# A change to a kernel

A Trainium2 kernel in raw Bass. Each change is traced through the code before it is run; then its result is given, and at the end why.

## The inputs

From the reference program:

~~~python
kernel_name = 'mk_xattn_ffn_d1_seqx_r4_9196b7'
~~~

The reference program's inputs, by name, type and shape:

~~~text
x: float32 [4, 512, 512]
ctx_1024: float32 [4, 512, 256]
L0_xattn_in_proj_w: float32 [512, 256]
L0_xattn_conv_w: float32 [512, 1, 4]
L0_xattn_conv_b: float32 [512]
L0_xattn_x_proj_w: float32 [48, 512]
L0_xattn_dt_proj_w: float32 [512, 16]
L0_xattn_dt_proj_b: float32 [512]
L0_xattn_A_log: float32 [512, 16]
L0_xattn_D: float32 [512]
L0_ffn_gate_w: float32 [16, 512]
L0_ffn_w_gate_up: float32 [16, 512, 704]
L0_ffn_w_down: float32 [16, 352, 512]
L0_ffn_shared_gate_up: float32 [512, 1408]
L0_ffn_shared_down: float32 [704, 512]
~~~

## The kernel

This version passes the check below. Parts that the changes do not touch are left out, as marked.

~~~python
import concourse.bass as bass
from concourse import mybir
from contextlib import ExitStack
F32 = mybir.dt.float32
I32 = mybir.dt.int32
U32 = mybir.dt.uint32
F32R = mybir.dt.float32r
ALU = mybir.AluOpType
ACT = mybir.ActivationFunctionType
AX = mybir.AxisListType
P = 128
B, L = 4, 512
DM, H = 256, 512
DT, NE = H // P, 16
NS, RK = 16, 16
NX = RK + 1 + 2 * NS
I = 352
IT = [(0, 128), (128, 128), (256, 96)]
KH = H // P
T = B * L
NT = T // P
TB = L // P
K = 2
UNITS = T * K // P + NE - 1
SPARE = 2 * P
EPS = 1e-5
GRP = 4
NG = NS // GRP
STEPS = DT * NS
RING_H, RING_G, RING_P = 3, 6, 2
POOL_N = (1, 5, 9, 13)
DVE_N = tuple(n for n in range(NS) if n not in POOL_N)
ORDER = (0, 2, 3, 1, 4, 6, 7, 5, 8, 10, 11, 9, 12, 14, 15, 13)
NV, NP = len(DVE_N), len(POOL_N)
SKIP_AT, DU_AT = 8, 2
EXPS_AT, SOFT_AT, LOGS_AT, GAP_AT, CLEAR_AT = (3, 4, 5, 6), (5, 6, 7, 8), 8, (10, 11, 12, 13), 10
RSTD_AFTER = 1
BEYOND = 2240
SWISH_AFTER = 1
SPLIT = 10
PE_AT = (1, 1, 2, 4, 4, 4, 4, 5, 5, 5, 6, 8, 8, 8, 8, 9, 10)
LATE_AT = (0, 0, 0, 0, 1, 2, 3, 4, 5, 6, 6, 6, 6, 6, 6, 6, 6)
XN_TURN_AT = (12, 9)
GATE_AT, HT_AT, XN_AT, XNT_AT = 9, 4, (14, 10), (15, 15)
TAKE_AT, LOGITS_AT, GATED_AT, HIDDEN_AT, STATS_AT, ADD_AT = 2, 5, 4, (12, 15), (8, 1), 15
def last_in_bank(k):
    if k >= RING_H:
        return k - RING_H
    return max(m for m in range(STEPS) if m % RING_H == k) - STEPS
def by_vector(n):
    return sum(m < n for m in DVE_N)
def by_pool(n):
    return sum(m < n for m in POOL_N)
def program(nc, x, ctxT, inT, convw, convb, xpT, dtT, dtb, alog, dskip, gateT, wgu, wdn, sgu, sdn, out):
    bc_d = nc.dram_tensor("bc_scratch", [B, 2 * NS, L], F32, kind="Internal").ap()
    u_d = nc.dram_tensor("u_scratch", [B, P, DT, L], F32, kind="Internal").ap()
    dt_d = nc.dram_tensor("dt_scratch", [B, P, DT, L], F32, kind="Internal").ap()
    sz_d = nc.dram_tensor("silu_z_scratch", [B, P, DT, L], F32, kind="Internal").ap()
    x1_d = nc.dram_tensor("x1_scratch", [T, H], F32, kind="Internal").ap()
    xn_d = nc.dram_tensor("xn_scratch", [T + SPARE, H], F32, kind="Internal").ap()
    def batch_rows(t, b):
        return t[bass.ds(b * L, L), :].rearrange("(t p) h -> p t h", p=P)
    with ExitStack() as stack:
        def sb(name, shape, dt=F32):
            return stack.enter_context(nc.sbuf_tensor(name, shape, dt))
        def sem(name):
            return stack.enter_context(nc.semaphore(name))
        bank = [stack.enter_context(nc.psum_tensor(f"bank{i}", [P, 512], F32)) for i in range(8)]
        XIN, XDB, DTP = bank[0:2], bank[2], bank[4:8]
        SZT = ((bank[3], bank[3], bank[2], bank[3]), (bank[3], bank[2], bank[3], bank[2]))
        HS, Y, GU, YO, TP = bank[0:3], bank[3], bank[4:6], bank[6], bank[7]
        G, U = GU
        LG = YO[:, 0:NE]
        RANK, TOT, TABLE = bank[0], bank[3], bank[7]
        TX, TH, ROUNDED = bank[3], bank[7], bank[0:3]
# ... lines 76 to 90 left out
        halves = sb("halves", [P, TB])
        pre = ExitStack()
        def psb(name, shape, dt=F32):
            return pre.enter_context(nc.sbuf_tensor(name, shape, dt))
        p_in = psb("p_in", [P, 2, H])
        p_ctx = [psb("p_ctx0", [P, 2, L])]
        p_acc = psb("p_acc", [P, DT, L])
        p_u = psb("p_u", [P, DT, L])
        p_sz = psb("p_sz", [P, TB, H])
        p_x = [psb("p_x0", [P, TB, H])]
# ... lines 101 to 103 left out
        p_e = psb("p_e", [P, DT, L])
# ... lines 105 to 108 left out
        p_mv = psb("p_mv", [P, TB, 2])
        p_ve = psb("p_ve", [P, TB])
        p_rs = psb("p_rs", [P, TB])
# ... lines 112 to 116 left out
        dbu = scan.enter_context(nc.sbuf_tensor("dbu", [P, NS, L], F32))
        gs = scan.enter_context(nc.sbuf_tensor("gs", [P, RING_G, L], F32))
# ... lines 119 to 133 left out
        f_nm = sb("f_nm", [P, TB])
# ... lines 135 to 141 left out
        def msb(name, shape, dt=F32):
            return slots.enter_context(nc.sbuf_tensor(name, shape, dt))
# ... lines 144 to 153 left out
        e_gu1 = raw.enter_context(nc.sbuf_tensor("e_gu1", [P, KH, 2 * I], F32))
# ... lines 155 to 192 left out
        bcs = both.enter_context(nc.sbuf_tensor("bcs", [P, 2, NS, L], F32))
# ... lines 194 to 208 left out
        names = """in_loaded conv_loaded const_loaded weights_loaded ctx_loaded z0_loaded z1_loaded consts_made tables_made
# ... lines 210 to 217 left out
            trash_stored rt_max rt_exp rt_mask rt_rank rt_oh rt_table tables_ready
            gu0_loaded gu1_loaded gate_split gu_split dn_loaded dn_split rounded_done lo_done xT_split e_taken hT_split gidx_ready w_copied
            gx0_loaded gx1_loaded ex_ready exT_copied eg_ready eu_ready esg_ready eh_ready ehT_ready ehT_copied
            ey_ready ey_taken scattered tstat_done route_step idx_step waits_passed""".split()
        s = {n: sem(n) for n in names}
        (in_loaded, conv_loaded, const_loaded, weights_loaded, ctx_loaded, z0_loaded, z1_loaded, consts_made, tables_made,
         xin_ready, acc_ready, conv_done, u_ready, u_stored, xd_ready, xd_copied, bc_stored,
# ... lines 225 to 246 left out
        at = names.index("ex_ready")
        (ex_ready, exT_copied, eg_ready, eu_ready, esg_ready, eh_ready, ehT_ready, ehT_copied,
         ey_ready, ey_taken, scattered, tstat_done, route_step, idx_step, waits_passed) = [s[n] for n in names[at:at + 15]]
        block = stack.enter_context(nc.Block())
        def held(eng):
            eng.sem_inc(waits_passed)
        def from_one(eng, count):
            eng.sem_inc(count, 1)
        def wait(eng, sem_, count):
            if count > 0:
                eng.wait_ge(sem_, count)
        @block.sync
        def _(sp):
            for count in (out_stored, xn0_stored, xn1_stored):
                from_one(sp, count)
            def load_ctx(b):
                wait(sp, xin_ready, (b - 1) * DT)
                sp.dma_start(p_ctx[b % 2][:], ctxT[b:b + 1].rearrange("a (t p) l -> p (a t) l", p=P)).then_inc(ctx_loaded, 16)
            def load_x(b):
                wait(sp, z_turned, (b - 1) * TB)
                sp.dma_start(p_x[b % 2][:], batch_rows(x, b)).then_inc(z_loaded[b % 2], 16)
            def dt_store(b):
                sp.wait_ge(dt_ready, b * DT + DT)
                sp.dma_start(dt_d[b:b + 1].rearrange("a p t l -> p (a t) l"), p_dt[:]).then_inc(dt_stored, 16)
            def sz_store(b):
                sp.wait_ge(sz_ready, b * TB + TB)
                sp.dma_start(sz_d[b:b + 1].rearrange("a p t l -> p (a t) l"), p_sz[:]).then_inc(sz_stored, 16)
            def u_store(b):
                sp.wait_ge(u_ready, b * DT + DT)
                sp.dma_start(u_d[b:b + 1].rearrange("a p t l -> p (a t) l"), p_u[:]).then_inc(u_stored, 16)
            def bc_store(b):
                sp.wait_ge(xd_copied, b + 1)
                sp.dma_start(bc_d[b:b + 1].rearrange("a n l -> (a n) l"), p_xd[RK + 1:NX, :]).then_inc(bc_stored, 16)
            def load_bc(b, g, which):
                dst, row, done = ((Bs, 0, b_loaded), (Cs, NS, c_loaded))[which]
                src = bc_d[bass.ds(b, 1), row + g * GRP:row + (g + 1) * GRP, :].rearrange("a n l -> a (n l)")
                sp.dma_start(dst[:, g * GRP:(g + 1) * GRP, :].rearrange("p n l -> p (n l)"),
                             src.to_broadcast([P, GRP * L])).then_inc(done[g], 16)
            def load_dtu(b, q):
                par = q % 2
                sp.dma_start(m_dt[:, par, :], dt_d[bass.ds(b, 1), :, q, :].rearrange("a p l -> p (a l)")).then_inc(d_loaded[par], 16)
                sp.dma_start(m_u[:, par, :], u_d[bass.ds(b, 1), :, q, :].rearrange("a p l -> p (a l)")).then_inc(u_loaded[par], 16)
            def load_xsz(b, q):
                par = q % 2
                sp.dma_start(m_x[:, par], batch_rows(x, b)[:, :, q * P:(q + 1) * P]).then_inc(x_loaded[par], 16)
                sp.dma_start(m_szT[:, par, :], sz_d[bass.ds(b, 1), :, q, :].rearrange("a p l -> p (a l)")).then_inc(s_loaded[par], 16)
            for dst, src in ((c_conv[:], convw), (c_convb[:], convb)):
                sp.dma_start(dst, src).then_inc(conv_loaded, 16)
            sp.dma_start(p_in[:], inT.rearrange("(t p) n -> p t n", p=P)).then_inc(in_loaded, 16)
            load_ctx(0)
            sp.dma_start(p_x[0][:], batch_rows(x, 0)).then_inc(z_loaded[0], 16)
            xp_rows = xpT.rearrange("(t p) n -> p t n", p=P)
            for dst, src in ((p_xp[:, :, 0:RK], xp_rows[:, :, 0:RK]), (p_xp[:, :, RK + 1:NX], xp_rows[:, :, RK:RK + 2 * NS]),
# ... lines 300 to 303 left out
            load_ctx(1)
            sp.dma_start(p_x[1][:], batch_rows(x, 1)).then_inc(z_loaded[1], 16)
            sp.wait_ge(ctx_loaded, 32)
            load_ctx(2)
# ... lines 308 to 320 left out
            load_bc(0, 1, 0)
            load_bc(0, 2, 0)
            u_store(2)
            dt_store(1)
            bc_store(2)
            sz_store(2)
            load_bc(0, 3, 0)
            load_bc(0, 0, 1)
            load_dtu(0, 0)
            load_dtu(0, 1)
            load_bc(0, 1, 1)
            dt_store(2)
            sz_store(3)
            u_store(3)
            sp.wait_ge(z_turned, B * TB)
            sp.wait_ge(sz_stored, 16)
            load_xsz(0, 0)
# ... lines 338 to 349 left out
            def xt_load(j, jb):
                sp.wait_ge(x1_stored, jb * 16 * DT + 16 * DT)
                sp.dma_start(xt[:, j[1], :], x1_d[bass.ds(j[0] * P, P), :]).then_inc(xt_loaded[j[1]], 16)
            def xn_store(j):
                sp.wait_ge(xn_ready, j[0] + 1)
                sp.dma_start(xn_d[bass.ds(j[0] * P + SPARE, P), :], f_xn[:, j[1] % 2, :]).then_inc(xn_stored[j[1] % 2], 16)
            def out_store(f):
                sp.wait_ge(down_added, 1 + f[0] + 1)
                sp.dma_start(out[bass.ds(f[0] * P, P), :], xt[:, (f[1] + 2) % 4, :]).then_inc(out_stored, 16)
            def slot(b, q, rows, last=False):
                i = b * DT + q
                later = not (isinstance(b, int) and b == 0 and q == 0)
                more = later and not (last and q == DT - 1)
                nb, nq = (b, q + 1) if q < DT - 1 else (b + 1, 0)
                new_bc = q == DT - 1 and not last
                j = ((b - 1) * DT + q, q)
                if more:
                    sp.wait_ge(exp_done, i * NS)
                    sp.wait_ge(w_ready, i)
                    sp.wait_ge(du_ready, i)
                    held(sp)
                    load_dtu(nb, nq)
                if new_bc:
                    for g in range(NG):
                        sp.wait_ge(dbu_ready, i * NG + g + 1)
                        load_bc(b + 1, g, 0)
                if later:
                    x1_store(*((b, q - 1) if q else (b - 1, DT - 1)), i - 1)
                if more:
                    sp.wait_ge(x1_stored, i * 16)
                    held(sp)
                    load_xsz(nb, nq)
                if rows:
                    sp.wait_ge(out_stored, 1 + j[0] * 16)
                    held(sp)
                    if q == 0:
                        xt_load(j, b - 1)
                    if q < TB - 1:
                        xt_load((j[0] + 1, q + 1), b - 1)
                if new_bc:
                    for g in range(NG):
                        sp.wait_ge(g_ready, i * NV + by_vector(g * GRP + GRP))
                        sp.wait_ge(gp_ready, i * NP + by_pool(g * GRP + GRP))
                        load_bc(b + 1, g, 1)
                        if rows and g == 2:
                            out_store(j)
                            xn_store(j)
                elif rows:
                    out_store(j)
                    xn_store(j)
# ... lines 400 to 414 left out
            def load_gu(e, ring):
                sp.dma_start(e_gu[ring][:], wgu[bass.ds(e, 1)].rearrange("a (t p) n -> p (a t) n", p=P)).then_inc(gu_loaded[ring], 16)
            def load_dn(e):
                sp.dma_start(e_dn[:, 0:2, :], wdn[bass.ds(e, 1), 0:2 * P, :].rearrange("a (t p) n -> p (a t) n", p=P)).then_inc(dn_loaded, 16)
                sp.dma_start(e_dn[0:IT[2][1], 2, :], wdn[bass.ds(e, 1), 2 * P:I, :].rearrange("a p n -> (a p) n")).then_inc(dn_loaded, 16)
            x1_store(B - 1, DT - 1, B * DT - 1)
            first = NT - TB
            sp.wait_ge(out_stored, 1 + first * 16)
            for q in range(2):
                xt_load((first + q, q), B - 1)
            sp.wait_ge(ymm_done, B * STEPS)
            load_gu(0, 0)
            load_dn(0)
            out_store((first, 0))
            sp.wait_ge(out_stored, 1 + (first + 1) * 16)
            xt_load((first + 2, 2), B - 1)
            xn_store((first, 0))
            out_store((first + 1, 1))
            sp.wait_ge(out_stored, 1 + (first + 2) * 16)
            xt_load((NT - 1, TB - 1), B - 1)
            for q in range(1, TB):
                xn_store((first + q, q))
            for f in range(first + 2, NT + 1):
                out_store((f, f % TB))
# ... lines 439 to 456 left out
        def _(pe):
            mm = nc.tensor.matmul
            for count in (xnT_ready, hT_ready, down_ready, eu_ready, ey_ready):
                from_one(pe, count)
            pe.wait_ge(in_loaded, 16)
            def x_in(b, q):
                if q == 0:
                    pe.wait_ge(ctx_loaded, b * 16 + 16)
                wait(pe, conv_done, b * DT + q - 1)
                for t in range(2):
                    last = mm(XIN[q % 2][:], p_in[:, t, q * P:(q + 1) * P], p_ctx[b % 2][:, t, :], start=t == 0, stop=t == 1)
                last.then_inc(xin_ready, 1)
            def z_turn(b, q):
                pe.wait_ge(z_norm, b * TB + q + 1)
                final = b == B - 1
                if q == 0:
                    wait(pe, sz_ready, b * TB)
                elif q == (1 if final else 2):
                    pe.wait_ge(xd_copied, b + (not final))
                else:
                    pe.wait_ge(sz_ready, b * TB + ((0, 1, 0, 2), (0, 0, 1, 2))[final][q])
                for t in range(TB):
                    last = nc.tensor.transpose(SZT[final][q][:, t * P:(t + 1) * P], p_x[b % 2][:, q, t * P:(t + 1) * P], ident[:])
                last.then_inc(z_turned, 1)
            def x_dbl(b):
                wait(pe, sz_ready, b * TB + TB * (b == B - 1))
                for q in range(DT):
                    pe.wait_ge(u_ready, b * DT + q + 1)
                    last = mm(XDB[0:NX, :], p_xp[:, q, :], p_u[:, q, :], start=q == 0, stop=q == DT - 1)
                last.then_inc(xd_ready, 1)
            def dt_in(b, q):
                pe.wait_ge(xd_copied, b + 1)
                wait(pe, dt_ready, (b - 1) * DT + q + 1)
                mm(DTP[q][:], p_dtw[:, q * P:(q + 1) * P], p_xd[0:RK + 1, :], start=True, stop=True).then_inc(dtp_ready, 1)
            for q in range(DT):
                x_in(0, q)
            x_in(1, 0)
            x_in(1, 1)
            pe.wait_ge(consts_made, 7)
            pe.wait_ge(const_loaded, 16 * 7)
            for b in range(B - 1):
                z_turn(b, 0)
                x_dbl(b)
                z_turn(b, 1)
                x_in(b + 1, 2)
                dt_in(b, 0)
                z_turn(b, 2)
                z_turn(b, 3)
                dt_in(b, 1)
                x_in(b + 1, 3)
                dt_in(b, 2)
                dt_in(b, 3)
                if b < B - 2:
                    x_in(b + 2, 0)
                    x_in(b + 2, 1)
            for q in range(TB):
                z_turn(B - 1, q)
            x_dbl(B - 1)
            for q in range(DT):
                dt_in(B - 1, q)
            def add_turned(tile, first, final):
                for t in range(TB):
                    last = mm(Y[:, t * P:(t + 1) * P], tile[:, t * P:(t + 1) * P], ident[:], is_transpose=True,
# ... lines 520 to 587 left out
            def slot(b, q, rows):
                i = b * DT + q
                late, early = [], []
                if rows:
                    f = ((b - 1) * DT + q, q)
                    late = shared(f, f[0] + 1, residual=True)[SPLIT:]
                    early = shared((f[0] + 1, (q + 1) % TB), f[0] + 1)[:SPLIT]
                elif q == DT - 1:
                    early = shared((0, 0), 0)[:SPLIT]
                if rows:
                    router(f, f[0], f[0])
                for piece in early[0:PE_AT[0]] + late[0:LATE_AT[0]]:
                    piece()
                for n in range(NS):
                    y_sum(b, q, n)
                    for piece in early[PE_AT[n]:PE_AT[n + 1]] + late[LATE_AT[n]:LATE_AT[n + 1]]:
                        piece()
                    if rows and n == XN_TURN_AT[q > 0]:
                        xn_turn(f, i)
# ... lines 607 to 615 left out
            def whole(f, routed):
                for piece in shared(f, routed):
                    piece()
# ... lines 619 to 647 left out
            def expert_of(k):
                e = pe.value_load(t_expi[0:1, bass.ds(k, 1)], min_val=0, max_val=NE - 1)
                return e, e % 2
# ... lines 651 to 714 left out
        def _(act):
# ... lines 716 to 719 left out
            def conv_first(b, q):
                act.wait_ge(xin_ready, b * DT + q + 1)
                f(p_acc[:, q, :], XIN[q % 2][:], ACT.Identity, scale=c_conv[:, q, 3:4], bias=c_convb[:, q:q + 1]).then_inc(acc_ready, 1)
            def conv_again(b, q):
                act.wait_ge(u_ready, (b - 1) * DT + q + 1)
                conv_first(b, q)
            def silu_u(b):
                wait(act, u_stored, b * 16)
                for q in range(DT):
                    act.wait_ge(conv_done, b * DT + q + 1)
                    f(p_u[:, q, :], p_acc[:, q, :], ACT.Silu).then_inc(u_ready, 1)
            def silu_z(b, q):
                if q == 0:
                    wait(act, sz_stored, b * 16)
                act.wait_ge(z_turned, b * TB + q + 1)
                f(p_sz[:, q, :], SZT[b == B - 1][q][:], ACT.Silu).then_inc(sz_ready, 1)
            def xd_copy(b):
                act.wait_ge(xd_ready, b + 1)
                wait(act, bc_stored, b * 16)
                f(p_xd[:], XDB[0:NX, :], ACT.Identity, bias=ident[0:NX, RK:RK + 1]).then_inc(xd_copied, 1)
            def exps(b, q):
                act.wait_ge(dtp_ready, b * DT + q + 1)
                wait(act, gap_ready, (b - 1) * DT + q + 1)
                f(p_e[:, q, :], DTP[q][:], ACT.Abs).then_inc(abs_done, 1)
                act.wait_ge(abs_done, b * DT + q + 1)
                f(p_e[:, q, :], p_e[:, q, :], ACT.Exp, scale=-1.0).then_inc(e_ready, 1)
            def logs(b):
                for q in range(DT):
                    act.wait_ge(wm_ready, b * DT + q + 1)
                    f(p_e[:, q, :], DTP[q][:], ACT.Ln, bias=1.0).then_inc(ln_ready, 1)
            for q in range(DT):
                conv_first(0, q)
            for b in range(B - 1):
                silu_u(b)
                conv_again(b + 1, 0)
                conv_again(b + 1, 1)
                silu_z(b, 0)
                xd_copy(b)
                silu_z(b, 1)
                conv_again(b + 1, 2)
                silu_z(b, 2)
                silu_z(b, 3)
                if b == 0:
                    act.wait_ge(const_loaded, 16 * 7)
                    f(c_a[:], c_alog[:], ACT.Exp).then_inc(a_exp, 1)
                exps(b, 0)
                conv_again(b + 1, 3)
                for q in range(1, DT):
                    exps(b, q)
                logs(b)
            for q in range(TB):
                silu_z(B - 1, q)
            silu_u(B - 1)
            act.wait_ge(a_ready, 1)
            def decay(b, q, n):
                k = q * NS + n
                if not (isinstance(b, int) and b == 0 and k < RING_H):
                    m = last_in_bank(k)
                    if m % NS in POOL_N:
                        act.wait_ge(scan_done, b * STEPS + m + 1)
                    else:
                        act.wait_ge(g_ready, (b * DT + m // NS) * NV + by_vector(m % NS) + 1)
                if isinstance(b, int) and b == 0 and k == 2:
                    act.wait_ge(xd_copied, B)
                if n == 0:
                    act.wait_ge(d_loaded[q % 2], b * 32 + (q // 2) * 16 + 16)
                f(HS[k % RING_H][:], m_dt[:, q % 2, :], ACT.Exp, scale=c_a[:, q, n:n + 1]).then_inc(exp_done, 1)
# ... lines 787 to 792 left out
            def gate(fx, c):
                act.wait_ge(gate_ready, 2 * fx[0] + c + 1)
                act.wait_ge(h_ready, 1 + 2 * fx[0])
                f(f_sg[:, c, :], GU[c][:, 0:I], ACT.Tanh, scale=0.5)
                f(f_g[:, c, :], GU[c][:, 0:I], ACT.Copy, scale=0.5).then_inc(sg_ready, 1)
                act.wait_ge(sg_ready, 2 * fx[0] + c + 1)
                f(f_sg[:, c, :], f_sg[:, c, :], ACT.Identity, bias=1.0).then_inc(raised, 1)
            def hT_copy(fx, c):
                act.wait_ge(hT_ready, 1 + 2 * fx[0] + c + 1)
                act.wait_ge(down_ready, 1 + fx[0])
                f(f_hT[:, c, 0:2, :], GU[c][:, 0:2 * P].rearrange("p (t j) -> p t j", t=2), ACT.Copy)
                f(f_hT[0:96, c, 2, :], GU[c][0:96, 2 * P:3 * P], ACT.Copy).then_inc(hT_copied, 1)
            def xn(j, stored):
                act.wait_ge(norm_ready, j[0] + 1)
                act.wait_ge(xn_stored[j[1] % 2], 1 + stored)
                act.wait_ge(xnT_ready, 1 + j[0] - (isinstance(j[0], int) and j[0] > 0))
                f(f_xn[:, j[1] % 2, :], xt[:, j[1], :], ACT.Identity, scale=f_rs[:, j[1]:j[1] + 1], bias=f_nm[:, j[1]:j[1] + 1]).then_inc(xn_ready, 1)
# ... lines 810 to 813 left out
            def lg_copy(fx):
                act.wait_ge(lg_ready, fx[0] + 1)
                f(logits[:, bass.ds(fx[0], 1), :].rearrange("p a e -> p (a e)"), LG, ACT.Copy).then_inc(lg_copied, 1)
            def row_out(fx):
                act.wait_ge(down_ready, 1 + fx[0] + 1)
                f(xt[:, (fx[1] + 2) % 4, :], YO[:], ACT.Copy).then_inc(down_added, 1)
            def slot(b, q, rows):
                j = ((b - 1) * DT + q, q)
                first = isinstance(b, int) and b == 0 and q == 0
                for n in range(NS):
                    decay(b, q, n)
                    if first and n == 1:
                        xd_copy(B - 1)
                    if first and n in EXPS_AT:
                        exps(B - 1, EXPS_AT.index(n))
                    if first and n == LOGS_AT:
                        logs(B - 1)
                    if rows and n == ADD_AT:
                        row_out(j)
                    if rows and n == LOGITS_AT:
                        lg_copy(j)
                    if n == DU_AT:
                        skip(b, q)
                    if rows and n == HT_AT:
                        hT_copy(j, 0)
                        hT_copy(j, 1)
                    if n == GATE_AT:
                        for c in range(2):
                            if rows:
                                gate((j[0] + 1, (q + 1) % TB), c)
                            elif q == DT - 1:
                                gate((0, 0), c)
                    if rows and n == XN_AT[q > 0]:
                        xn(j, ((b - 1) * 2 + q // 2) * 16)
                    if rows and n == XNT_AT[q > 0]:
                        xnT_copy(j, j[0])
# ... lines 850 to 863 left out
            def xn_of(q):
                xn((first + q, q), ((first + q) // 2) * 16)
            def xnT_of(q):
                xnT_copy((first + q, q), first + q - 1)
# ... lines 868 to 939 left out
        def _(pool):
# ... lines 941 to 950 left out
            g.affine_select(out=upper[:], in_=upper[:], compare_op=ALU.is_gt, fill=0.0, base=0,
                            pattern=[[1, P]], channel_multiplier=-1).then_inc(consts_made, 1)
            g.iota(iota_row[:], [[1, P]], base=0, channel_multiplier=0, allow_small_or_imprecise_dtypes=True).then_inc(consts_made, 1)
            g.iota(part[:], [[0, 1]], base=0, channel_multiplier=1, allow_small_or_imprecise_dtypes=True).then_inc(tables_made, 1)
            pool.wait_ge(consts_made, 7)
            def normalise(b):
                pool.wait_ge(z_var, b + 1)
                g.tensor_tensor(p_rs[:], p_ve[:], halves[:], ALU.pow).then_inc(z_rstd, 1)
                pool.wait_ge(z_rstd, b + 1)
                for q in range(TB):
                    row = p_x[b % 2][:, q, :]
                    g.tensor_scalar(row, row, p_mv[:, q, 0:1], p_rs[:, q:q + 1], ALU.subtract, ALU.mult).then_inc(z_norm, 1)
            for b in range(B):
                normalise(b)
            def slot(b, q, rows):
                i = b * DT + q
                pool.wait_ge(u_loaded[q % 2], b * 32 + (q // 2) * 16 + 16)
                pool.wait_ge(d_loaded[q % 2], b * 32 + (q // 2) * 16 + 16)
                if not (isinstance(i, int) and i == 0):
                    pool.wait_ge(dbu_ready, i * NG)
                g.tensor_tensor(m_w[:, 0, :], m_u[:, q % 2, :], m_dt[:, q % 2, :], ALU.mult).then_inc(w_ready, 1)
                pool.wait_ge(w_ready, i + 1)
                for gr in range(NG):
                    if isinstance(i, int) and i == 0:
                        for done, count in (((xin_ready, B * DT),), ((u_ready, B * DT),), ((u_stored, 16 * B), (xd_ready, B)), ((sz_stored, 16 * B),))[gr]:
                            pool.wait_ge(done, count)
                    else:
                        times_c(*((b, q - 1) if q else (b - 1, DT - 1)), POOL_N[gr])
                    pool.wait_ge(b_loaded[gr], b * 16 + 16)
                    if not (isinstance(b, int) and i == 0):
                        pool.wait_ge(scan_done, (i - 1) * NS + gr * GRP + GRP)
                    part_ = dbu[:, gr * GRP:(gr + 1) * GRP, :]
                    w = m_w[:, 0:1, :].to_broadcast([P, GRP, L])
                    g.tensor_tensor(part_, Bs[:, gr * GRP:(gr + 1) * GRP, :], w, ALU.mult).then_inc(dbu_ready, 1)
                    if rows and gr == SWISH_AFTER:
                        swish(((b - 1) * DT + q, q))
                    if rows and q == 1 and gr == RSTD_AFTER:
                        rstd(((b - 1) * DT, 0))
                if rows and q:
                    rstd(((b - 1) * DT + q, q))
# ... lines 991 to 1075 left out
        def _(dve):
# ... lines 1077 to 1080 left out
            def z_stats(b):
                dve.wait_ge(z_loaded[b % 2], b // 2 * 16 + 16)
                for t in range(TB):
                    last = v.bn_stats(p_st[:, t, :], p_x[b % 2][:, t, :])
                last.then_inc(zstat_done, 1)
                dve.wait_ge(zstat_done, b * 2 + 1)
                wait(dve, z_norm, b * TB)
                for t in range(TB):
                    last = v.bn_aggr(p_mv[:, t, :], p_st[:, t, :])
                last.then_inc(zstat_done, 1)
                dve.wait_ge(zstat_done, b * 2 + 2)
                v.tensor_scalar(p_ve[:], p_mv[:, :, 0:2][:, :, 1], EPS, None, ALU.add).then_inc(z_var, 1)
            def taps(b, q):
                dve.wait_ge(acc_ready, b * DT + q + 1)
                for back in range(1, 4):
                    if back > 1:
                        dve.wait_ge(tap_done, (b * DT + q) * 2 + back - 1)
                    a = p_acc[:, q, back:L]
                    ins = v.scalar_tensor_tensor(a, XIN[q % 2][:, 0:L - back], c_conv[:, q, 3 - back:4 - back], a, ALU.mult, ALU.add)
                    ins.then_inc(tap_done if back < 3 else conv_done, 1)
            def soft(b, q):
                dve.wait_ge(e_ready, b * DT + q + 1)
                wait(dve, dt_stored, b * 16)
                v.scalar_tensor_tensor(p_dt[:, q, :], DTP[q][:], 0.0, p_e[:, q, :], ALU.max, ALU.add).then_inc(sum_ready, 1)
                dve.wait_ge(sum_ready, b * DT + q + 1)
                v.tensor_scalar(DTP[q][:], p_e[:, q, :], 1.0, 1.0, ALU.add, ALU.subtract).then_inc(wm_ready, 1)
            def gap(b, q):
                dve.wait_ge(ln_ready, b * DT + q + 1)
                v.tensor_tensor(DTP[q][:], p_e[:, q, :], DTP[q][:], ALU.subtract).then_inc(gap_ready, 1)
            def total(b, q):
                dve.wait_ge(gap_ready, b * DT + q + 1)
                v.scalar_tensor_tensor(p_dt[:, q, :], DTP[q][:], 0.0, p_dt[:, q, :], ALU.min, ALU.add).then_inc(dt_ready, 1)
            taps(0, 0)
            taps(0, 1)
            z_stats(0)
            taps(0, 2)
            taps(0, 3)
            z_stats(1)
            for b in range(B - 1):
                for q in range(3):
                    taps(b + 1, q)
                soft(b, 0)
                taps(b + 1, 3)
                for q in range(1, DT):
                    soft(b, q)
                if b == 0:
                    dve.wait_ge(a_exp, 1)
                    v.tensor_scalar(c_a[:], c_a[:], -1.0, None, ALU.mult).then_inc(a_ready, 1)
                if b + 2 < B:
                    z_stats(b + 2)
                for q in range(DT):
                    gap(b, q)
                for q in range(DT):
                    total(b, q)
            def scan(b, q, n):
                k = q * NS + n
                if n % GRP == 0:
                    dve.wait_ge(dbu_ready, (b * DT + q) * NG + n // GRP + 1)
                dve.wait_ge(exp_done, b * STEPS + k + 1)
                h = HS[k % RING_H][:]
                to = h
                if n in POOL_N:
                    i, at = b * DT + q, by_pool(n)
                    if not (isinstance(i, int) and i == 0 and at < RING_P):
                        dve.wait_ge(gp_ready, i * NP + at - RING_P + 1)
                    to = h_p[:, at % RING_P, :]
                v.tensor_tensor_scan(to, h, dbu[:, n, :], 0.0, ALU.mult, ALU.add).then_inc(scan_done, 1)
# ... lines 1148 to 1192 left out
            def slot(b, q, rows):
                i = b * DT + q
                later = not (isinstance(b, int) and b == 0 and q == 0)
                j = ((b - 1) * DT + q, q)
                for n in range(NS):
                    scan(b, q, n)
                    if isinstance(b, int) and b == 0:
                        if q == 0 and n in SOFT_AT:
                            soft(B - 1, SOFT_AT.index(n))
                        if q == 0 and n in GAP_AT:
                            gap(B - 1, GAP_AT.index(n))
                        if q == 0 and n - 1 in GAP_AT:
                            total(B - 1, GAP_AT.index(n - 1))
                        if q == 2 and n == CLEAR_AT:
                            clear()
                    if n and n - 1 in DVE_N:
                        times_c(b, q, n - 1)
                    if n == TAKE_AT and later:
                        take_y(*((b, i - 1, q - 1) if q else (b - 1, i - 1, DT - 1)), i - DT if rows else 0)
                    if n == GATED_AT and later:
                        gated(*((b, i - 1, q - 1) if q else (b - 1, i - 1, DT - 1)))
                    for c in range(2):
                        if n == HIDDEN_AT[c]:
                            if rows:
                                hidden((j[0] + 1, (q + 1) % TB), c)
                            elif q == DT - 1:
                                hidden((0, 0), c)
                    if rows:
                        if n == STATS_AT[q > 0]:
                            stats(j, b - 1)
                times_c(b, q, NS - 1)
# ... lines 1224 to 1235 left out
            PIECES = 2 * KH + 3
            def split(e, ring, end, stages=(0, 1, 2)):
                gate, up = [[(P, t, half * I, I) for t in range(KH)] for half in range(2)]
                dn = [(n, t, 0, H) for t, (r, n) in enumerate(IT)]
                for stage, at, raw, hi, lo, loaded, used, done, pieces in (
                        (0, 0, e_gu[ring], e_gu_hi, e_gu_lo, gu_loaded[ring], eu_ready, gate_split, gate),
                        (1, KH, e_gu[ring], e_gu_hi, e_gu_lo, gu_loaded[ring], eu_ready, gu_split, up),
                        (2, 2 * KH, e_dn, e_dn_hi, e_dn_lo, None, ey_ready, dn_split, dn)):
                    if stage not in stages:
                        continue
                    def rounded(j):
                        n, t, c, w = pieces[j]
                        if at + j > 2:
                            dve.wait_ge(lo_done, e * PIECES + at + j - 2)
                        v.tensor_copy(ROUNDED[(at + j) % 3][0:n, 0:w].bitcast(F32R), raw[0:n, t, c:c + w]).then_inc(rounded_done, 1)
                    def parts(j):
                        n, t, c, w = pieces[j]
                        hi_part = ROUNDED[(at + j) % 3]
                        dve.wait_ge(rounded_done, e * PIECES + at + j + 1)
                        v.tensor_copy(hi[0:n, ring, t, c:c + w], hi_part[0:n, 0:w].bitcast(F32R))
                        v.tensor_tensor(lo[0:n, ring, t, c:c + w], raw[0:n, t, c:c + w], hi_part[0:n, 0:w], ALU.subtract).then_inc(lo_done, 1)
                    if loaded is None:
                        dve.wait_ge(dn_loaded, (e + 1) * 32)
                    else:
                        dve.wait_ge(loaded, (e - ring) * 8 + 16)
                    rounded(0)
                    if end is not None:
                        dve.wait_ge(used, 1 + end)
                    for j in range(len(pieces)):
                        if j + 1 < len(pieces):
                            rounded(j + 1)
                        parts(j)
                    dve.wait_ge(lo_done, e * PIECES + at + len(pieces))
                    dve.sem_inc(done, 1)
# ... lines 1270 to 1370 left out
_INS = ["x", "ctxT", "inT", "convw", "convb", "xpT", "dtT", "dtb", "alog", "dskip", "gateT", "wgu", "wdn", "sgu", "sdn"]
def kernel(x, ctx_1024, L0_xattn_in_proj_w, L0_xattn_conv_w, L0_xattn_conv_b, L0_xattn_x_proj_w, L0_xattn_dt_proj_w,
# ... lines 1373 to 1377 left out
    def by_channel(a):
        a = np.asarray(a)
        return a.reshape(DT, P, -1).transpose(1, 0, 2)
# ... lines 1381 to 1391 left out
    for name in _INS:
        arrays[f"in_{name}"] = np.ascontiguousarray(data[name])
        args.append(nc.dram_tensor(f"in_{name}", list(data[name].shape), F32, kind="ExternalInput").ap())
    out = nc.dram_tensor("out_rows", [T + SPARE, H], F32, kind="ExternalOutput").ap()
# ... lines 1396 to 1399 left out
~~~

## The check

Each version is built for the chip and then run in the instruction-level simulator with its race detector on. The run must end, and the outputs must be finite and agree with the reference within bounds. A version can fail by a data race, a semaphore race, a deadlock, NaN or inf, wrong values, a read of memory that it has not written, or a refusal by the build. The simulator fills memory that was never written with NaN and refuses most reads of bytes that still belong to an earlier tile.

## Change 1, to the kernel above

~~~diff
--- before.py
+++ after.py
@@ -33,16 +33,17 @@
 ORDER = (0, 2, 3, 1, 4, 6, 7, 5, 8, 10, 11, 9, 12, 14, 15, 13)
 NV, NP = len(DVE_N), len(POOL_N)
 SKIP_AT, DU_AT = 8, 2
-EXPS_AT, SOFT_AT, LOGS_AT, GAP_AT, CLEAR_AT = (3, 4, 5, 6), (5, 6, 7, 8), 8, (10, 11, 12, 13), 10
+EXPS_AT, SOFT_AT, LOGS_AT, GAP_AT, CLEAR_AT = (3, 4, 5, 6), 7, 8, (11, 12, 13, 14), 10
 RSTD_AFTER = 1
 BEYOND = 2240
-SWISH_AFTER = 1
+SWISH_AFTER = 0
+BY_SCALAR = (1, 2)
 SPLIT = 10
-PE_AT = (1, 1, 2, 4, 4, 4, 4, 5, 5, 5, 6, 8, 8, 8, 8, 9, 10)
-LATE_AT = (0, 0, 0, 0, 1, 2, 3, 4, 5, 6, 6, 6, 6, 6, 6, 6, 6)
+PE_AT = (3, 3, 4, 4, 5, 5, 6, 6, 7, 7, 8, 8, 9, 9, 9, 10, 10)
+LATE_AT = (0, 0, 0, 1, 1, 2, 2, 3, 3, 5, 5, 6, 6, 6, 6, 6, 6)
 XN_TURN_AT = (12, 9)
-GATE_AT, HT_AT, XN_AT, XNT_AT = 9, 4, (14, 10), (15, 15)
-TAKE_AT, LOGITS_AT, GATED_AT, HIDDEN_AT, STATS_AT, ADD_AT = 2, 5, 4, (12, 15), (8, 1), 15
+GATE_AT, HT_AT, XN_AT, XNT_AT = (6, 8), 2, (14, 10), (15, 15)
+TAKE_AT, LOGITS_AT, GATED_AT, HIDDEN_AT, STATS_AT, ADD_AT = 2, 5, 4, (9, 13), (8, 1), 15
 def last_in_bank(k):
     if k >= RING_H:
         return k - RING_H
@@ -67,7 +68,7 @@
             return stack.enter_context(nc.semaphore(name))
         bank = [stack.enter_context(nc.psum_tensor(f"bank{i}", [P, 512], F32)) for i in range(8)]
         XIN, XDB, DTP = bank[0:2], bank[2], bank[4:8]
-        SZT = ((bank[3], bank[3], bank[2], bank[3]), (bank[3], bank[2], bank[3], bank[2]))
+        SZT = ((bank[3], bank[3], bank[2], bank[3]), (bank[3], bank[0], bank[1], bank[3]))
         HS, Y, GU, YO, TP = bank[0:3], bank[3], bank[4:6], bank[6], bank[7]
         G, U = GU
         LG = YO[:, 0:NE]
@@ -218,7 +219,7 @@
             trash_stored rt_max rt_exp rt_mask rt_rank rt_oh rt_table tables_ready
             gu0_loaded gu1_loaded gate_split gu_split dn_loaded dn_split rounded_done lo_done xT_split e_taken hT_split gidx_ready w_copied
             gx0_loaded gx1_loaded ex_ready exT_copied eg_ready eu_ready esg_ready eh_ready ehT_ready ehT_copied
-            ey_ready ey_taken scattered tstat_done route_step idx_step waits_passed""".split()
+            ey_ready ey_taken scattered tstat_done route_step idx_step waits_passed row_scaled norm_made in_rest""".split()
         s = {n: sem(n) for n in names}
         (in_loaded, conv_loaded, const_loaded, weights_loaded, ctx_loaded, z0_loaded, z1_loaded, consts_made, tables_made,
          xin_ready, acc_ready, conv_done, u_ready, u_stored, xd_ready, xd_copied, bc_stored,
@@ -247,6 +248,7 @@
         at = names.index("ex_ready")
         (ex_ready, exT_copied, eg_ready, eu_ready, esg_ready, eh_ready, ehT_ready, ehT_copied,
          ey_ready, ey_taken, scattered, tstat_done, route_step, idx_step, waits_passed) = [s[n] for n in names[at:at + 15]]
+        row_scaled, norm_made, in_rest = s["row_scaled"], s["norm_made"], s["in_rest"]
         block = stack.enter_context(nc.Block())
         def held(eng):
             eng.sem_inc(waits_passed)
@@ -290,10 +292,12 @@
                 par = q % 2
                 sp.dma_start(m_x[:, par], batch_rows(x, b)[:, :, q * P:(q + 1) * P]).then_inc(x_loaded[par], 16)
                 sp.dma_start(m_szT[:, par, :], sz_d[bass.ds(b, 1), :, q, :].rearrange("a p l -> p (a l)")).then_inc(s_loaded[par], 16)
+            in_rows = inT.rearrange("(t p) n -> p t n", p=P)
+            load_ctx(0)
+            sp.dma_start(p_in[:, :, 0:2 * P], in_rows[:, :, 0:2 * P]).then_inc(in_loaded, 16)
+            sp.dma_start(p_in[:, :, 2 * P:H], in_rows[:, :, 2 * P:H]).then_inc(in_rest, 16)
             for dst, src in ((c_conv[:], convw), (c_convb[:], convb)):
                 sp.dma_start(dst, src).then_inc(conv_loaded, 16)
-            sp.dma_start(p_in[:], inT.rearrange("(t p) n -> p t n", p=P)).then_inc(in_loaded, 16)
-            load_ctx(0)
             sp.dma_start(p_x[0][:], batch_rows(x, 0)).then_inc(z_loaded[0], 16)
             xp_rows = xpT.rearrange("(t p) n -> p t n", p=P)
             for dst, src in ((p_xp[:, :, 0:RK], xp_rows[:, :, 0:RK]), (p_xp[:, :, RK + 1:NX], xp_rows[:, :, RK:RK + 2 * NS]),
@@ -321,13 +325,13 @@
             load_bc(0, 1, 0)
             load_bc(0, 2, 0)
             u_store(2)
+            load_dtu(0, 0)
             dt_store(1)
             bc_store(2)
+            load_dtu(0, 1)
             sz_store(2)
+            load_bc(0, 0, 1)
             load_bc(0, 3, 0)
-            load_bc(0, 0, 1)
-            load_dtu(0, 0)
-            load_dtu(0, 1)
             load_bc(0, 1, 1)
             dt_store(2)
             sz_store(3)
@@ -422,16 +426,16 @@
             sp.wait_ge(out_stored, 1 + first * 16)
             for q in range(2):
                 xt_load((first + q, q), B - 1)
-            sp.wait_ge(ymm_done, B * STEPS)
-            load_gu(0, 0)
-            load_dn(0)
             out_store((first, 0))
             sp.wait_ge(out_stored, 1 + (first + 1) * 16)
             xt_load((first + 2, 2), B - 1)
+            sp.wait_ge(ymm_done, B * STEPS)
+            load_gu(0, 0)
             xn_store((first, 0))
             out_store((first + 1, 1))
             sp.wait_ge(out_stored, 1 + (first + 2) * 16)
             xt_load((NT - 1, TB - 1), B - 1)
+            load_dn(0)
             for q in range(1, TB):
                 xn_store((first + q, q))
             for f in range(first + 2, NT + 1):
@@ -462,25 +466,34 @@
             def x_in(b, q):
                 if q == 0:
                     pe.wait_ge(ctx_loaded, b * 16 + 16)
+                if b == 0 and q == 2:
+                    pe.wait_ge(in_rest, 16)
                 wait(pe, conv_done, b * DT + q - 1)
                 for t in range(2):
                     last = mm(XIN[q % 2][:], p_in[:, t, q * P:(q + 1) * P], p_ctx[b % 2][:, t, :], start=t == 0, stop=t == 1)
                 last.then_inc(xin_ready, 1)
             def z_turn(b, q):
-                pe.wait_ge(z_norm, b * TB + q + 1)
+                if b == 0 and q in BY_SCALAR:
+                    pe.wait_ge(row_scaled, BY_SCALAR.index(q) + 1)
+                else:
+                    pe.wait_ge(z_norm, b * TB + (q + 1 if b else 2 + q // 3 * 2))
                 final = b == B - 1
                 if q == 0:
                     wait(pe, sz_ready, b * TB)
-                elif q == (1 if final else 2):
-                    pe.wait_ge(xd_copied, b + (not final))
+                elif final and q < 3:
+                    pe.wait_ge(conv_done, b * DT + q + 2)
+                elif q == 2:
+                    pe.wait_ge(xd_copied, b + 1)
                 else:
-                    pe.wait_ge(sz_ready, b * TB + ((0, 1, 0, 2), (0, 0, 1, 2))[final][q])
+                    pe.wait_ge(sz_ready, b * TB + (1 if final else (0, 1, 0, 2)[q]))
                 for t in range(TB):
                     last = nc.tensor.transpose(SZT[final][q][:, t * P:(t + 1) * P], p_x[b % 2][:, q, t * P:(t + 1) * P], ident[:])
                 last.then_inc(z_turned, 1)
-            def x_dbl(b):
-                wait(pe, sz_ready, b * TB + TB * (b == B - 1))
+            def x_dbl(b, between=lambda: None):
+                wait(pe, sz_ready, b * TB)
                 for q in range(DT):
+                    if q == DT - 1:
+                        between()
                     pe.wait_ge(u_ready, b * DT + q + 1)
                     last = mm(XDB[0:NX, :], p_xp[:, q, :], p_u[:, q, :], start=q == 0, stop=q == DT - 1)
                 last.then_inc(xd_ready, 1)
@@ -491,24 +504,30 @@
             for q in range(DT):
                 x_in(0, q)
             x_in(1, 0)
-            x_in(1, 1)
             pe.wait_ge(consts_made, 7)
             pe.wait_ge(const_loaded, 16 * 7)
             for b in range(B - 1):
-                z_turn(b, 0)
-                x_dbl(b)
-                z_turn(b, 1)
+                if b:
+                    z_turn(b, 0)
+                x_dbl(b, between=lambda: z_turn(b, 1) if b else None)
+                if b:
+                    z_turn(b, 3)
+                x_in(b + 1, 1)
+                if b == 0:
+                    z_turn(b, 0)
+                dt_in(b, 0)
+                if b == 0:
+                    z_turn(b, 1)
+                z_turn(b, 2)
+                dt_in(b, 1)
+                dt_in(b, 2)
+                if b == 0:
+                    z_turn(b, 3)
+                dt_in(b, 3)
                 x_in(b + 1, 2)
-                dt_in(b, 0)
-                z_turn(b, 2)
-                z_turn(b, 3)
-                dt_in(b, 1)
                 x_in(b + 1, 3)
-                dt_in(b, 2)
-                dt_in(b, 3)
                 if b < B - 2:
                     x_in(b + 2, 0)
-                    x_in(b + 2, 1)
             for q in range(TB):
                 z_turn(B - 1, q)
             x_dbl(B - 1)
@@ -723,15 +742,15 @@
             def conv_again(b, q):
                 act.wait_ge(u_ready, (b - 1) * DT + q + 1)
                 conv_first(b, q)
-            def silu_u(b):
-                wait(act, u_stored, b * 16)
-                for q in range(DT):
-                    act.wait_ge(conv_done, b * DT + q + 1)
-                    f(p_u[:, q, :], p_acc[:, q, :], ACT.Silu).then_inc(u_ready, 1)
+            def silu_u(b, q):
+                if q == 0:
+                    wait(act, u_stored, b * 16)
+                act.wait_ge(conv_done, b * DT + q + 1)
+                f(p_u[:, q, :], p_acc[:, q, :], ACT.Silu).then_inc(u_ready, 1)
             def silu_z(b, q):
                 if q == 0:
                     wait(act, sz_stored, b * 16)
-                act.wait_ge(z_turned, b * TB + q + 1)
+                act.wait_ge(z_turned, b * TB + ((1, 2, 4, 3)[q] if 0 < b < B - 1 else q + 1))
                 f(p_sz[:, q, :], SZT[b == B - 1][q][:], ACT.Silu).then_inc(sz_ready, 1)
             def xd_copy(b):
                 act.wait_ge(xd_ready, b + 1)
@@ -743,34 +762,53 @@
                 f(p_e[:, q, :], DTP[q][:], ACT.Abs).then_inc(abs_done, 1)
                 act.wait_ge(abs_done, b * DT + q + 1)
                 f(p_e[:, q, :], p_e[:, q, :], ACT.Exp, scale=-1.0).then_inc(e_ready, 1)
-            def logs(b):
-                for q in range(DT):
-                    act.wait_ge(wm_ready, b * DT + q + 1)
-                    f(p_e[:, q, :], DTP[q][:], ACT.Ln, bias=1.0).then_inc(ln_ready, 1)
+            def scale_row(q):
+                act.wait_ge(norm_made, 1)
+                row = p_x[0][:, q, :]
+                f(row, row, ACT.Identity, scale=p_rs[:, q:q + 1], bias=f_nm[:, q:q + 1]).then_inc(row_scaled, 1)
+            def log(b, q):
+                act.wait_ge(wm_ready, b * DT + q + 1)
+                f(p_e[:, q, :], DTP[q][:], ACT.Ln, bias=1.0).then_inc(ln_ready, 1)
+            act.wait_ge(consts_made, 2)
+            f(p_rs[:], halves[:], ACT.Silu)
             for q in range(DT):
                 conv_first(0, q)
             for b in range(B - 1):
-                silu_u(b)
+                silu_u(b, 0)
                 conv_again(b + 1, 0)
-                conv_again(b + 1, 1)
-                silu_z(b, 0)
+                for q in range(1, DT):
+                    silu_u(b, q)
+                if b:
+                    silu_z(b, 0)
+                    silu_z(b, 1)
+                else:
+                    for q in BY_SCALAR:
+                        scale_row(q)
                 xd_copy(b)
-                silu_z(b, 1)
-                conv_again(b + 1, 2)
-                silu_z(b, 2)
-                silu_z(b, 3)
-                if b == 0:
+                if b:
+                    silu_z(b, 3)
+                    conv_again(b + 1, 1)
+                    silu_z(b, 2)
+                else:
+                    conv_again(b + 1, 1)
+                    for q in range(TB):
+                        silu_z(b, q)
                     act.wait_ge(const_loaded, 16 * 7)
                     f(c_a[:], c_alog[:], ACT.Exp).then_inc(a_exp, 1)
-                exps(b, 0)
+                for q in range(DT):
+                    exps(b, q)
+                conv_again(b + 1, 2)
+                log(b, 0)
+                log(b, 1)
                 conv_again(b + 1, 3)
-                for q in range(1, DT):
-                    exps(b, q)
-                logs(b)
+                log(b, 2)
+                log(b, 3)
+            for q in range(DT):
+                silu_u(B - 1, q)
             for q in range(TB):
                 silu_z(B - 1, q)
-            silu_u(B - 1)
             act.wait_ge(a_ready, 1)
+            act.wait_ge(sz_ready, B * TB - 1)
             def decay(b, q, n):
                 k = q * NS + n
                 if not (isinstance(b, int) and b == 0 and k < RING_H):
@@ -827,7 +865,8 @@
                     if first and n in EXPS_AT:
                         exps(B - 1, EXPS_AT.index(n))
                     if first and n == LOGS_AT:
-                        logs(B - 1)
+                        for k in range(DT):
+                            log(B - 1, k)
                     if rows and n == ADD_AT:
                         row_out(j)
                     if rows and n == LOGITS_AT:
@@ -837,12 +876,12 @@
                     if rows and n == HT_AT:
                         hT_copy(j, 0)
                         hT_copy(j, 1)
-                    if n == GATE_AT:
-                        for c in range(2):
-                            if rows:
-                                gate((j[0] + 1, (q + 1) % TB), c)
-                            elif q == DT - 1:
-                                gate((0, 0), c)
+                    if n in GATE_AT:
+                        c = GATE_AT.index(n)
+                        if rows:
+                            gate((j[0] + 1, (q + 1) % TB), c)
+                        elif q == DT - 1:
+                            gate((0, 0), c)
                     if rows and n == XN_AT[q > 0]:
                         xn(j, ((b - 1) * 2 + q // 2) * 16)
                     if rows and n == XNT_AT[q > 0]:
@@ -957,9 +996,15 @@
                 pool.wait_ge(z_var, b + 1)
                 g.tensor_tensor(p_rs[:], p_ve[:], halves[:], ALU.pow).then_inc(z_rstd, 1)
                 pool.wait_ge(z_rstd, b + 1)
+                if b == 0:
+                    g.tensor_tensor(f_nm[:], f_nm[:], p_rs[:], ALU.mult).then_inc(norm_made, 1)
                 for q in range(TB):
+                    if b == 0 and q in BY_SCALAR:
+                        continue
                     row = p_x[b % 2][:, q, :]
-                    g.tensor_scalar(row, row, p_mv[:, q, 0:1], p_rs[:, q:q + 1], ALU.subtract, ALU.mult).then_inc(z_norm, 1)
+                    g.tensor_scalar(row, row, p_mv[:, q, 0:1], p_rs[:, q:q + 1], ALU.subtract, ALU.mult).then_inc(z_norm, 1 if b else 2)
+                if b == 0:
+                    pool.wait_ge(row_scaled, len(BY_SCALAR))
             for b in range(B):
                 normalise(b)
             def slot(b, q, rows):
@@ -1089,6 +1134,8 @@
                     last = v.bn_aggr(p_mv[:, t, :], p_st[:, t, :])
                 last.then_inc(zstat_done, 1)
                 dve.wait_ge(zstat_done, b * 2 + 2)
+                if b == 0:
+                    v.tensor_scalar(f_nm[:], p_mv[:, :, 0:2][:, :, 0], -1.0, None, ALU.mult)
                 v.tensor_scalar(p_ve[:], p_mv[:, :, 0:2][:, :, 1], EPS, None, ALU.add).then_inc(z_var, 1)
             def taps(b, q):
                 dve.wait_ge(acc_ready, b * DT + q + 1)
@@ -1110,28 +1157,32 @@
             def total(b, q):
                 dve.wait_ge(gap_ready, b * DT + q + 1)
                 v.scalar_tensor_tensor(p_dt[:, q, :], DTP[q][:], 0.0, p_dt[:, q, :], ALU.min, ALU.add).then_inc(dt_ready, 1)
-            taps(0, 0)
-            taps(0, 1)
+            for q in range(DT):
+                taps(0, q)
             z_stats(0)
-            taps(0, 2)
-            taps(0, 3)
-            z_stats(1)
+            taps(1, 0)
             for b in range(B - 1):
-                for q in range(3):
-                    taps(b + 1, q)
-                soft(b, 0)
-                taps(b + 1, 3)
-                for q in range(1, DT):
+                if b:
+                    z_stats(b + 1)
+                    taps(b + 1, 0)
+                    for q in range(DT):
+                        total(b - 1, q)
+                taps(b + 1, 1)
+                if b == 0:
+                    z_stats(1)
+                taps(b + 1, 2)
+                for q in range(DT):
                     soft(b, q)
                 if b == 0:
                     dve.wait_ge(a_exp, 1)
                     v.tensor_scalar(c_a[:], c_a[:], -1.0, None, ALU.mult).then_inc(a_ready, 1)
-                if b + 2 < B:
-                    z_stats(b + 2)
-                for q in range(DT):
-                    gap(b, q)
-                for q in range(DT):
-                    total(b, q)
+                gap(b, 0)
+                gap(b, 1)
+                taps(b + 1, 3)
+                gap(b, 2)
+                gap(b, 3)
+            for q in range(DT):
+                total(B - 2, q)
             def scan(b, q, n):
                 k = q * NS + n
                 if n % GRP == 0:
@@ -1197,8 +1248,9 @@
                 for n in range(NS):
                     scan(b, q, n)
                     if isinstance(b, int) and b == 0:
-                        if q == 0 and n in SOFT_AT:
-                            soft(B - 1, SOFT_AT.index(n))
+                        if q == 0 and n == SOFT_AT:
+                            for k in range(DT):
+                                soft(B - 1, k)
                         if q == 0 and n in GAP_AT:
                             gap(B - 1, GAP_AT.index(n))
                         if q == 0 and n - 1 in GAP_AT:
~~~

### Trace

1. Hunks in order.
 - Constants: slot-0 placement of soft and gap; `SWISH_AFTER` 0; `PE_AT`, `LATE_AT`, `GATE_AT`, `HT_AT`, `HIDDEN_AT`; new `BY_SCALAR`.
 - `SZT` of the last batch: banks 3, 0, 1, 3.
 - Semaphores `row_scaled`, `norm_made`, `in_rest`.
 - SP: `p_in` in two halves, ctx first; `load_dtu(0, 0/1)` and `load_bc(0, 0, 1)` earlier; tail `load_gu`/`load_dn` moved.
 - PE: waits of `x_in`, `z_turn`, `x_dbl`; new preamble order.
 - ACT: `silu_u` per q, warm-up Silu into `p_rs`, `scale_row`, `log`, new order, wait `sz_ready` 15.
 - Pool: rows 1 and 2 of batch 0 skipped, `f_nm` product.
 - DVE: `f_nm` from the mean, new order, `total` deferred by one batch.

2. `p_in` halves. Columns 0..255 serve q=0,1 under `in_loaded` 16. Columns 256..511 serve q=2,3; `if b == 0 and q == 2: pe.wait_ge(in_rest, 16)` covers both, as PE waits in program order. Closed.

3. Batch 0 normalisation. DVE writes `f_nm` = -mean, then `z_var` reaches 1. Pool waits for that, makes `p_rs`, waits `z_rstd`, multiplies `f_nm` and raises `norm_made`. ACT computes x*rs - mean*rs, the same value as subtract-then-multiply. Rows 0 and 3 add 2 each to `z_norm`, total 4. `z_turn(0,0)` waits for 2+0=2 and q=3 for 2+2=4; rows 1 and 2 wait for `row_scaled` 1 and 2. Batch 1 starts at 4+1. Could Pool rewrite `p_rs` under ACT? `pool.wait_ge(row_scaled, len(BY_SCALAR))` closes that. `p_mv` is rewritten only after `z_norm` 4, and ACT does not read it.

4. Warm-up write of `p_rs`: is it ordered before Pool's write? It precedes `conv_first(0,0..3)` on ACT. DVE's `taps(0,3)` waits for `acc_ready` 4 and now comes before `z_stats(0)`, so `z_var` 1 follows it. The Trainium skill (PSUM page) says ScalarE's queue is strict FIFO, and `hT_copy` signals two operations with the second's increment. Closed. That `halves` is ready at `consts_made` 2 is in left-out lines.

5. `f_nm` is declared after `pre`; whether its bytes overlie a preamble buffer depends on left-out closing lines. It stays open and is not a shown fault.

6. XIN banks. `x_in(b,q)` waits for `conv_done` b*4+q-1, the taps of two tiles before. First: `x_in(1,0)` waits for 3, `taps(0,2)`. Middle: `x_in(2,3)` waits for 10, `taps(2,1)`. Last: `x_in(3,3)` waits for 14. Every reuse of bank 0 or 1 is covered.

7. SZT for b=1: order of turns is 0, 1, 3, 2. q=0 bank 3 waits for `sz_ready` 4; q=1 bank 3 waits for 5; q=3 bank 3 waits for 6; q=2 bank 2 waits for `xd_copied` 2. ACT waits for `z_turned` 4+(1,2,4,3): 5, 6, then 7 for q=3, 8 for q=2. Matches. For b=0 the turns are 0,1,2,3 with ACT in that order: `sz_ready` 1 before q=1, 2 before q=3. Matches. `x_dbl(1)` overwrites bank 2 after `sz_ready` 4, covering `silu_z(0,2)`.

8. Last batch. q=1 writes bank 0 after `conv_done` 15 (`taps(3,2)`), q=2 writes bank 1 after 16 (`taps(3,3)`), q=3 writes bank 3 after `sz_ready` 13. `x_dbl(3)` needs only `sz_ready` 12, since no final z sits in bank 2. Then decay writes HS banks 0 and 1: `act.wait_ge(sz_ready, B * TB - 1)` is 15, so `silu_z(3,0..2)` have completed; bank 2 waits for `xd_copied` 4. What protects bank 3, whose `sz_ready` 16 wait left `x_dbl`? `silu_z(3,3)` precedes every decay on ACT, so a product reached through `exp_done` follows its completion by FIFO. The body of `y_sum` is left out.

9. Deferred `total`. `total(0,*)` runs in DVE trip b=1, after `z_stats(2)` and `taps(2,0)`. `dt_in(1,0)` waits for `dt_ready` 1. Cycle? `taps(2,0)` needs `conv_again(2,0)`, after `silu_u(1,0)`, and `x_in(2,0)`, which ends PE trip 0 and needs `conv_done` 7. `z_stats(2)` needs x batch 2, loaded after `z_turned` 4 from PE trip 0. The old DVE also ran `z_stats(2)` before `total(0)`, so the SP order cannot have `dt_store(0)` before that load. No cycle. In trip 2, `z_stats(3)` needs `z_turned` 8 and thus `dt_ready` 1, and, as SP issues `load_x(3)` after `dt_store(0)`, `dt_ready` 4; `total(0,*)` of trip 1 gives both counts. `soft(1,0)` waits for `dt_stored` 16 after `total(0)` on the same queue. `total(2)` after the loop feeds `dt_in(3)`.

10. ACT/DVE/PE crossing, trip b=1: ACT exps 0-3, acc(2,2), log 0,1, acc(2,3), log 2,3. DVE taps(2,1), taps(2,2), soft 0-3, gap 0,1, taps(2,3), gap 2,3. PE ends with x_in(2,2), x_in(2,3), x_in(3,0), the last after `conv_done` 11. Each wait is met by an earlier entry.

11. `load_dtu(0, 0)` now comes before `dt_store(1)`, and has no wait of its own. Is `dt_d[0]` complete? It follows `u_store(2)`, which waits for `u_ready` 12. That needs `conv_done` 12, `taps(2,3)`, after `soft(1,0)` whose wait is `dt_stored` 16. `u_d[0]` is covered by `silu_u(1,0)`, which waits for `u_stored` 16. Closed. `bc_d[0]` reads already happened before this place.

12. Slot 0. DVE runs all softs after `scan(7)`; ACT logs follow decay(8). decay(7) needs g of n=4; decay(8) needs `scan_done` 6; neither waits behind soft. Gaps at 11-14 and totals at 12-15 all fit in 16 trips.

13. Steady slots. ACT gate c=0 at n=6: PE can pass order index 5 (element 6), so `PE_AT[6]`=6 pieces. The passing code released both gates with at most index 8 passed, 5 pieces, so the gates need at most 5; 6 suffices. Does swish after group 0 deadlock? Pool product 5 waits behind it; PE stops at index 7 (element 5), with `PE_AT[7]`=6 pieces issued, enough for gate c=1, and decay(8) needs only the scan of 5. Then swish ends. Hidden c=0 at n=9 has 7 pieces available. `shared`, `swish`, `hidden` bodies are left out, so their internal waits cannot be confirmed.

14. Tail. `load_gu` and `load_dn` both remain after `ymm_done` B*STEPS. The moved `xt_load` keeps its `out_stored` wait.

15. No printed line gives a fault. The riskiest new access is HS bank 0/1 after the final z turns, closed by the wait for `sz_ready` 15; the early `load_dtu` is closed by the `u_ready` 12 chain. Left-out allocation of `f_nm` and the shared pieces remain the doubt. The forecast is a pass.

Verdict before the run: it passes the check (chance of passing: 70 in 100).

### Result

The version passed the check.

## Why change 1 passed

A near version failed with a semaphore race:

~~~text
SemaphoreRace: PE (I-700) waits for semaphore $100 in_loaded >= 16, which can be met by SP (I-55) (incremented it to 16) and also by SP (I-57) (incremented it to 32): on hardware the wait may pass after either.
~~~

From that version to this one (the hunks that bear on the fault; 12 others are left out):

~~~diff
--- before.py
+++ after.py
@@ -219,5 +220,5 @@
             gu0_loaded gu1_loaded gate_split gu_split dn_loaded dn_split rounded_done lo_done xT_split e_taken hT_split gidx_ready w_copied
             gx0_loaded gx1_loaded ex_ready exT_copied eg_ready eu_ready esg_ready eh_ready ehT_ready ehT_copied
-            ey_ready ey_taken scattered tstat_done route_step idx_step waits_passed""".split()
+            ey_ready ey_taken scattered tstat_done route_step idx_step waits_passed row_scaled norm_made in_rest""".split()
         s = {n: sem(n) for n in names}
         (in_loaded, conv_loaded, const_loaded, weights_loaded, ctx_loaded, z0_loaded, z1_loaded, consts_made, tables_made,
@@ -248,4 +249,5 @@
         (ex_ready, exT_copied, eg_ready, eu_ready, esg_ready, eh_ready, ehT_ready, ehT_copied,
          ey_ready, ey_taken, scattered, tstat_done, route_step, idx_step, waits_passed) = [s[n] for n in names[at:at + 15]]
+        row_scaled, norm_made, in_rest = s["row_scaled"], s["norm_made"], s["in_rest"]
         block = stack.enter_context(nc.Block())
         def held(eng):
@@ -292,7 +294,7 @@
                 sp.dma_start(m_szT[:, par, :], sz_d[bass.ds(b, 1), :, q, :].rearrange("a p l -> p (a l)")).then_inc(s_loaded[par], 16)
             in_rows = inT.rearrange("(t p) n -> p t n", p=P)
+            load_ctx(0)
             sp.dma_start(p_in[:, :, 0:2 * P], in_rows[:, :, 0:2 * P]).then_inc(in_loaded, 16)
-            load_ctx(0)
-            sp.dma_start(p_in[:, :, 2 * P:H], in_rows[:, :, 2 * P:H]).then_inc(in_loaded, 16)
+            sp.dma_start(p_in[:, :, 2 * P:H], in_rows[:, :, 2 * P:H]).then_inc(in_rest, 16)
             for dst, src in ((c_conv[:], convw), (c_convb[:], convb)):
                 sp.dma_start(dst, src).then_inc(conv_loaded, 16)
@@ -466,5 +468,5 @@
                     pe.wait_ge(ctx_loaded, b * 16 + 16)
                 if b == 0 and q == 2:
-                    pe.wait_ge(in_loaded, 32)
+                    pe.wait_ge(in_rest, 16)
                 wait(pe, conv_done, b * DT + q - 1)
                 for t in range(2):
~~~

The place is the split load of `p_in`. Two SP DMAs fill columns 0..255 and 256..511, and PE must start `x_in(0, 0)` on the first half alone. In this version the halves count separately: `.then_inc(in_loaded, 16)` and `.then_inc(in_rest, 16)`. `pe.wait_ge(in_loaded, 16)` can therefore be met only by the first half, and `pe.wait_ge(in_rest, 16)` at `b == 0 and q == 2` only by the second.

The near version gave both DMAs `in_loaded` and waited for 16, then 32. Its message says PE (I-700) waiting for 16 can be met by SP (I-55) or by SP (I-57). The `load_ctx(0)` issued between them orders nothing.

The rule is in the message, and the Trainium skill's DMA page gives the reason: completion is not FIFO per issuing engine, and two DMAs in flight on one semaphore can fill each other's count. On a chip, 16 could be a mixture of increments from both halves, with part of columns 0..255 not landed. That outcome is not run.

`row_scaled` and `norm_made` likewise have their own counts, each raised by one engine.

The trace in hindsight. The forecast was right. Step 2 holds the deciding wait, but it closes on PE's program order and never says that the two DMAs may finish in either order.

Step 13 is false: "PE can pass order index 5 (element 6)". DVE issues `times_c` for 6 only after scan 7, whose decay follows gate c=0 on ACT. By the `y_sum` waits alone PE can pass index 4, so at most `PE_AT[5]`=5 pieces are out, not 6. That upper count equals the bound of 5 drawn from the old schedule. The use of `ORDER` is in left-out lines.

Steps 4, 5 and 13 leaned on left-out lines. The pass settles, for the simulator, the placement of `f_nm`, the readiness of `halves` and the gate waits.

To carry over. When one DMA load is split so that a consumer can start on the first part, check that each part has its own semaphore, or that the later part's increment is ordered after the wait or after the first part's increment; without such an order, a partial count on a shared one does not say which DMA landed.
